# A change to a kernel

A Trainium2 kernel in raw Bass. Each change is traced through the code before it is run; then its result is given, and at the end why.

## The inputs

From the reference program:

~~~python
kernel_name = 'mk_dlrm_tower_d1_rec_r8_37bd3c'
~~~

The reference program's inputs, by name, type and shape:

~~~text
dense_ctx: float32 [512, 16]
ids: int32 [512, 40]
tbl_0: float32 [1250, 64]
tbl_1: float32 [12500, 64]
tbl_2: float32 [12500, 64]
tbl_3: float32 [1250, 64]
tbl_4: float32 [125000, 64]
tbl_5: float32 [12500, 64]
tbl_6: float32 [12500, 64]
tbl_7: float32 [125000, 64]
tbl_8: float32 [1250, 64]
tbl_9: float32 [1000, 64]
tbl_10: float32 [1250, 64]
tbl_11: float32 [1000, 64]
tbl_12: float32 [1250, 64]
tbl_13: float32 [1250, 64]
tbl_14: float32 [1250, 64]
tbl_15: float32 [12500, 64]
tbl_16: float32 [12500, 64]
tbl_17: float32 [1250, 64]
tbl_18: float32 [1250, 64]
tbl_19: float32 [1250, 64]
tbl_20: float32 [1000, 64]
tbl_21: float32 [1000, 64]
tbl_22: float32 [1250, 64]
tbl_23: float32 [1250, 64]
tbl_24: float32 [12500, 64]
tbl_25: float32 [1000, 64]
tbl_26: float32 [125000, 64]
tbl_27: float32 [1250, 64]
tbl_28: float32 [1000, 64]
tbl_29: float32 [1250, 64]
tbl_30: float32 [1250, 64]
tbl_31: float32 [1250, 64]
tbl_32: float32 [1250, 64]
tbl_33: float32 [1000, 64]
tbl_34: float32 [1250, 64]
tbl_35: float32 [1250, 64]
tbl_36: float32 [1000, 64]
tbl_37: float32 [1000, 64]
tbl_38: float32 [1000, 64]
tbl_39: float32 [1000, 64]
W_top1: float32 [796, 512]
b_top1: float32 [512]
W_top2: float32 [512, 256]
b_top2: float32 [256]
W_top3: float32 [256, 1]
L0_rec_param: float32 [64, 780, 64]
~~~

## The kernel

This version passes the check below. Lines that stand in the diff are not repeated here, as marked.

~~~python
import concourse.bass as bass
# ... lines 2 to 17 stand in the diff
V_LAG = 1
H_LAG = 3
# ... lines 20 to 69 stand in the diff
        now = [x for x in SHARES if x[0] <= u][-1]
        shares = dict(zip(("scalar", "tensor", "pool"), now[1:]))
        shares["vector"] = 1 - sum(shares.values())
        for by in owed:
            owed[by] += shares[by] * d["cols"]
        may = [by for by in owed if shares[by] > 0]
        if "tensor" in may and (u - last_sum < SUM_GAP or d["cols"] < BANK or u + SUM_GAP + H_LAG >= len(units)):
            may.remove("tensor")
        if u + 2 >= len(units):
            may = ["vector"]
        d["by"] = max(may, key=lambda by: owed[by])
        owed[d["by"]] -= d["cols"]
        if d["by"] == "tensor":
            last_sum = u
def pairwise_tower_kernel(nc, dense_ctx, ids, tables, param, W_top1, b_top1, W_top2, b_top2, W_top3, out):
# ... lines 85 to 92 stand in the diff
    H1, H2 = W_top2.shape
# ... lines 94 to 103 stand in the diff
        return done_by("pool", u) + done_by("tensor", u)
# ... lines 105 to 147 stand in the diff
        ring = [u for u in range(NU) if units[u]["by"] in by]
# ... lines 149 to 160 stand in the diff
        def ps(name, shape):
            return ctx.enter_context(nc.psum_tensor(name, shape, F32))
        def sem(name):
# ... lines 164 to 196 stand in the diff
        reduced_v = sem("reduced_v")
        summed = sem("summed")
        reduced_h = sem("reduced_h")
        reduced_s = sem("reduced_s")
# ... lines 201 to 207 stand in the diff
        y_done = sem("y_done")
        y_ready = sem("y_ready")
        stored = sem("stored")
        WEIGHTS = 16 * 6
        def slot(u):
            by = units[u]["by"]
            if by in ("pool", "tensor"):
                ring, slots, reduced, n = prod_h, H_SLOTS, reduced_h, prepared(u) - 1
            elif by == "vector":
                ring, slots, reduced, n = prod_v, V_SLOTS, reduced_v, done_by(by, u) - 1
            else:
                ring, slots, reduced, n = prod_s, A_SLOTS, reduced_s, done_by(by, u) - 1
# ... lines 220 to 243 stand in the diff
            sp.dma_start(w2[:], W_top2.rearrange("(m p) n -> p m n", p=P)).then_inc(weights_in, 16)
# ... lines 245 to 252 stand in the diff
        @block.gpsimd
        def _(pool):
            pool.memset(ident[:], 0.0).then_inc(ident_zero, 1)
            pool.wait_ge(ident_zero, 1)
# ... lines 257 to 273 stand in the diff
                    pool.tensor_tensor(p[:, :, 0, :], p[:, :, 0, :], p[:, :, 1, :], ALU.add).then_inc(halved, 1)
# ... lines 275 to 295 stand in the diff
                    pe.wait_ge(dense_in, 16)
                pe.wait_ge(reduced_v, done_by("vector", u))
                if prepared(u):
                    pe.wait_ge(reduced_h, prepared(u))
                if done_by("scalar", u):
                    pe.wait_ge(reduced_s, done_by("scalar", u))
                take_abank()
                for c in range(PER):
# ... lines 304 to 328 stand in the diff
                                         start=(x == 0), stop=(x == M1 - 1))
                if what == "layer3":
                    for x in range(M2):
                        last = pe.matmul(abank[0:1, 0:PB], w3[:, x:x + 1], h2[:, s, x, :],
                                         start=(x == 0), stop=(x == M2 - 1))
                last.then_inc(abank_full, 1)
            def sum_unit(u):
                pe.wait_ge(multiplied, u + 1)
                if summed_unit[0] is not None:
                    pe.wait_ge(reduced_h, prepared(summed_unit[0]))
                summed_unit[0] = u
                v = slot(u)[0].rearrange("p (q k f) -> p k q f", k=SUMS, f=E // SUMS)
                to = vbank[:, 0:units[u]["cols"] // SUMS].rearrange("p (q f) -> p q f", f=E // SUMS)
# ... lines 342 to 394 stand in the diff
                    last = pe.matmul(upsum[2][:, n, 0:PB], w2[:, m, n * P:(n + 1) * P], h1[:, s, m, :],
                                     start=(m == 0), stop=(m == M1 - 1))
                    if m == M1 - 1:
                        last.then_inc(l2_done, 1)
            for n in range(M2):
                pe.wait_ge(h2_ready, n + 1)
                last = pe.matmul(abank[0:1, 0:PB], w3[:, n:n + 1], h2[:, s, n, :], start=(n == 0), stop=(n == M2 - 1))
            last.then_inc(y_done, 1)
        @block.vector
        def _(dve):
            def reduce(u):
                d = units[u]
                ring, n, slots, reduced = slot(u)
                blocks = d["blocks"]
                if d["by"] == "pool":
                    dve.wait_ge(halved, done_by("pool", u))
                    v = ring.rearrange("p (q h f) -> p q h f", h=2, f=E // 2)[:, :, 0, :]
                    v = v.rearrange("p (c q) f -> p c q f", c=blocks)
                elif d["by"] == "tensor":
                    dve.wait_ge(summed, done_by("tensor", u))
                    v = vbank[:, 0:d["cols"] // SUMS].rearrange("p (c q f) -> p c q f", c=blocks, f=E // SUMS)
                else:
# ... lines 417 to 462 stand in the diff
                    act.activation(yT[:, s * PB:(s + 1) * PB], abank[0:1, 0:PB], ACT.Copy).then_inc(abank_free, 1)
            def reduce(u):
                d = units[u]
                ring = slot(u)[0]
                act.wait_ge(multiplied, u + 1)
                for r in range(d["blocks"]):
                    for q in range(d["n"]):
                        at = (r * d["n"] + q) * E
# ... lines 471 to 490 stand in the diff
            act.wait_ge(y_done, 1)
            act.activation(yT[:, s * PB:(s + 1) * PB], abank[0:1, 0:PB], ACT.Copy).then_inc(y_ready, 1)
def kernel(**inputs):
    import numpy as np
    import concourse.bacc as bacc
    from concourse.bass_utils import run_bass_kernel_spmd
    nc = bacc.Bacc("TRN2", target_bir_lowering=False, num_devices=1)
    arrays = {}
    def give(name, a):
        a = np.ascontiguousarray(a)
        arrays[name] = a
        return nc.dram_tensor(name, a.shape, mybir.dt.from_np(a.dtype), kind="ExternalInput").ap()
    named = {n: give(n, inputs[n]) for n in ("dense_ctx", "ids", "W_top2")}
    for n in ("b_top1", "b_top2", "W_top3"):
        named[n] = give(n, np.asarray(inputs[n]).reshape(-1, P).T)
    B, N = inputs["ids"].shape
# ... lines 507 to 527 stand in the diff
    return r.results[0]["out"]
~~~

## The check

Each version is built for the chip and then run in the instruction-level simulator with its race detector on. The run must end, and the outputs must be finite and agree with the reference within bounds. A version can fail by a data race, a semaphore race, a deadlock, NaN or inf, wrong values, a read of memory that it has not written, or a refusal by the build. The simulator fills memory that was never written with NaN and refuses most reads of bytes that still belong to an earlier tile. The race detector takes semaphore waits and drains, with what follows from them, as order. Queue order serves between TensorE's matmuls and transposes, except in the row-tile case below; on another engine it does not order a compute instruction's write after an earlier compute instruction's read, whatever the distance. It also counts as data races, when nothing orders them, two engines on one PSUM bank and 32-partition quadrant, reads included; two matmuls from different row tiles of one tiling mode into one bank and quadrant; and two Pool instructions in which different Q7 cores both read or both write the same 16 partitions, the cores being counted from each operand's start partition. A wait on an engine's compute instruction covers its earlier compute instructions. Most reads of SBUF or PSUM bytes last written under another tensor's name are refused, padding included.

## Change 1, to the kernel above

~~~diff
--- before.py
+++ after.py
@@ -2,16 +2,18 @@
 from concourse import mybir
 from contextlib import ExitStack
 F32 = mybir.dt.float32
+F32R = mybir.dt.float32r
 U32 = mybir.dt.uint32
 ALU = mybir.AluOpType
 ACT = mybir.ActivationFunctionType
 AX_X = mybir.AxisListType.X
 P = 128
 BANK = 512
-PASSES = 1
 U_TILES = 3
 X_SLOTS = 4
-W_SLOTS = 3
+D_SLOTS = 2
+R_SLOTS = 2
+W_SLOTS = 6
 V_SLOTS = 3
 H_SLOTS = 4
 A_SLOTS = 3
@@ -20,50 +22,50 @@
 T_LAG = 2
 SUM_GAP = 4
 SUMS = 8
-TURN_BACK = 6
-GATHER_FROM, GATHER_STEP = 44, 1.6
-SHARES = [(0, 0.24, 0.2, 0.0), (130, 0.17, 0.16, 0.55)]
+AHEAD = 2
+LOW_AFTER = 2
+TURN_FROM, TURN_BACK, TURN_GAP = 24, 8, 3
+COPY_BACK = 5
+GATHER_FIRST, GATHER_BACK = 18, 18
+LAST_FIELDS = 2
+SHARES = [(0, 0.3, 0.15, 0.0), (60, 0.27, 0.14, 0.06), (150, 0.27, 0.14, 0.1)]
+LOW_BY_POOL = 8
 def cut_units(N, E, BB):
-    units, couples = [], []
-    per = BB // PASSES
-    for s in range(PASSES):
-        at_z = 0
-        for k in range(N // 2 - 1, -1, -1):
-            couples.append({"s": s, "k": k, "first": len(units)})
-            chunks = []
-            for half in (0, 1):
-                i = 2 * k + half
-                j, mine = i + 1, []
-                while j < N:
-                    n = min(2 * BANK // E, N - j)
-                    mine.append((half, i, j, n))
-                    j += n
-                chunks.append(mine)
-            for t in range(max(len(c) for c in chunks)):
-                now = [c[t] for c in chunks if t < len(c)]
-                at = {}
-                for half, i, j, n in now:
-                    at[half] = at_z
-                    at_z += n
-                for c in range(s * per, (s + 1) * per):
-                    for half, i, j, n in now:
-                        two = per > 1 and n * E <= BANK
-                        if two and (c - s * per) % 2:
-                            continue
-                        units.append({"s": s, "q": len(couples) - 1, "half": half, "i": i, "j": j, "n": n, "c": c,
-                                      "blocks": 2 if two else 1, "w": (j - 2 * k - 1 - half) * E, "z": at[half],
-                                      "cols": n * E * (2 if two else 1)})
-            couples[-1]["end"] = len(units)
-    return units, couples
+    units, loads = [], []
+    most = 2 * BANK // E
+    parts = [(range(N - 2, LAST_FIELDS - 1, -1), [(0, BB)]),
+             (range(LAST_FIELDS - 1, -1, -1), [(c, BB // 2) for c in range(0, BB, BB // 2)])]
+    at_w = at_z = 0
+    for fields, sets in parts:
+        chunks = []
+        for i in fields:
+            j = i + 1
+            while j < N:
+                n = min(most, N - j)
+                if not chunks or loads[-1]["width"] + n * E > most * E:
+                    loads.append({"at": at_w, "width": 0, "first": None})
+                chunks.append({"i": i, "j": j, "n": n, "load": len(loads) - 1, "w": loads[-1]["width"], "z": at_z})
+                loads[-1]["width"] += n * E
+                at_w += n * E
+                at_z += n
+                j += n
+        for first, count in sets:
+            for chunk in chunks:
+                blocks = min(count, most // chunk["n"])
+                blocks = 4 if blocks >= 4 else 2 if blocks >= 2 else 1
+                for c in range(first, first + count, blocks):
+                    load = loads[chunk["load"]]
+                    load["first"] = len(units) if load["first"] is None else load["first"]
+                    load["end"] = len(units) + 1
+                    units.append(dict(chunk, c=c, blocks=blocks, cols=blocks * chunk["n"] * E))
+    return units, loads
 def pair_order(N, E, BB):
-    units, _ = cut_units(N, E, BB)
     order = {}
-    for d in units:
-        if d["s"] == 0:
-            for q in range(d["n"]):
-                order[d["z"] + q] = (d["i"], d["j"] + q)
+    for d in cut_units(N, E, BB)[0]:
+        for q in range(d["n"]):
+            order[d["z"] + q] = (d["i"], d["j"] + q)
     return [order[at] for at in range(len(order))]
-def share_units(units, E):
+def share_units(units):
     owed = {"scalar": 0.0, "tensor": 0.0, "pool": 0.0, "vector": 0.0}
     last_sum = -SUM_GAP
     for u, d in enumerate(units):
@@ -85,8 +87,8 @@
     B, N = ids.shape
     E = tables[0].shape[1]
     BB = B // P
-    PER = BB // PASSES
-    COUPLES = N // 2
+    HALVES = 2
+    PER = BB // HALVES
     NP = N * (N - 1) // 2
     DC = dense_ctx.shape[1]
     Z = NP + DC
@@ -94,10 +96,13 @@
     G = -(-Z // P)
     M1, M2 = H1 // P, H2 // P
     PB = PER * P
-    assert 2 * E == P and B % (P * PASSES) == 0 and N % 2 == 0
-    units, couples = cut_units(N, E, BB)
-    NU, NQ = len(units), len(couples)
-    share_units(units, E)
+    FIRST = N - 2
+    assert 2 * E == P and BB == 4 and B <= BANK
+    units, loads = cut_units(N, E, BB)
+    NU, NL = len(units), len(loads)
+    share_units(units)
+    begins = [min(u for u in range(NU) if units[u]["i"] == i) for i in range(N - 1)]
+    ends = [max(u for u in range(NU) if units[u]["i"] == i) + 1 for i in range(N - 1)]
     def done_by(engine, u):
         return sum(1 for x in units[:u + 1] if x["by"] == engine)
     def prepared(u):
@@ -105,43 +110,60 @@
     def rows_of(g):
         return min(P, Z - g * P)
     def group_end(s, g):
-        return max(u for u in range(NU) if units[u]["s"] == s and units[u]["z"] + DC < (g + 1) * P)
-    def width(q):
-        return (N - 1 - 2 * couples[q]["k"]) * E
+        return max(u for u in range(NU) if units[u]["c"] < (s + 1) * PER and units[u]["c"] + units[u]["blocks"] > s * PER
+                   and units[u]["z"] + DC < (g + 1) * P)
+    EARLY = sum(1 for g in range(G) if group_end(0, g) < begins[LAST_FIELDS - 1])
+    LATE = list(range(EARLY, G))
     bank_at = {}
     taken_up = set()
     def place(u, what):
         while u in taken_up:
             u += 1
         taken_up.add(u)
-        bank_at[min(u, NU)] = bank_at.get(min(u, NU), []) + [what]
+        bank_at[u] = bank_at.get(u, []) + [what]
         return u + 1
-    for q in range(1, NQ):
-        back = 0 if q < COUPLES // 2 else TURN_BACK
-        place(max(couples[q]["first"] - back, couples[q - 1]["first"] + (1 if back else 0)), ("x", q, 0))
-    LATE = []
-    for s in range(PASSES):
-        at = 0
-        for g in range(G):
-            at = max(at, group_end(s, g) + 8)
-            if s + 1 == PASSES and at >= NU - 8:
-                LATE.append(g)
-            else:
-                at = place(at, ("group", s, g))
-        if s + 1 < PASSES:
-            for m in range(M1):
-                at = place(at + 3, ("layer1", s, m))
-            at += 4
-            for m in range(M2):
-                at = place(at + 4, ("layer2", s, m))
-            place(at + 6, ("layer3", s, 0))
+    for i in range(FIRST - 1, -1, -1):
+        if i > TURN_FROM:
+            bank_at.setdefault(begins[i], []).extend([("x", i, 0), ("x_low", i, 0)])
+            taken_up.add(begins[i])
         else:
-            assert LATE and LATE[0] > 0
-            for m in range(M1):
-                at = place(at, ("part", s, m))
-    bank_order = [("x", 0, 0)] + [e for u in range(NU + 1) for e in bank_at.get(u, [])]
+            at = max(begins[i] - TURN_BACK, begins[i + 1] + 1)
+            at = place(at, ("x", i, 0))
+            place(min(at - 1 + TURN_GAP, begins[i] - 1), ("x_low", i, 0))
+    steps = sorted((u, n) for u in bank_at for n in range(len(bank_at[u])))
+    for (u, n), (v, m) in zip(steps, steps[1:]):
+        if bank_at[u][n][0] == "x":
+            assert bank_at[v][m] == ("x_low", bank_at[u][n][1], 0)
+            taken_up.update(range(u, v + 1))
+    at = [0, 0]
+    for g in range(EARLY):
+        for s in range(HALVES):
+            at[s] = place(max(at[s], group_end(s, g) + 8), ("group", s, g))
+    after = max(at)
+    for s in range(HALVES):
+        for m in range(M1):
+            after = place(after, ("part", s, m))
+    assert after < group_end(0, G - 1)
+    after = 0
+    for g in LATE:
+        after = place(max(after, group_end(0, g) + 3), ("group", 0, g))
+    for m in range(M1):
+        after = place(after, ("layer1", 0, m))
+    for m in range(M2):
+        after = place(after + 1, ("layer2", 0, m))
+    place(after + 1, ("layer3", 0, 0))
+    for u in [u for u in bank_at if u > NU]:
+        bank_at.setdefault(NU, []).extend(bank_at.pop(u))
+    bank_order = [("x", FIRST, 0), ("x_low", FIRST, 0)] + [e for u in range(NU + 1) for e in bank_at.get(u, [])]
     bank_count = {e: n + 1 for n, e in enumerate(bank_order)}
     EVENTS = len(bank_order)
+    split_at = {}
+    for w in range(AHEAD, NL):
+        first = loads[w - AHEAD]["first"]
+        split_at.setdefault(("high", first), []).append(w)
+        split_at.setdefault(("low", min(first + LOW_AFTER, loads[w]["first"] - 1)), []).append(w)
+    def splits_by(pool, w):
+        return sum(1 for x in range(w + 1) if (x >= LOW_BY_POOL) == pool)
     sum_at = {u + T_LAG: u for u in range(NU) if units[u]["by"] == "tensor"}
     reduce_at = {}
     for by, lag, slots in ((("vector",), V_LAG, V_SLOTS), (("pool", "tensor"), H_LAG, H_SLOTS)):
@@ -149,12 +171,17 @@
         for n, u in enumerate(ring):
             after = min(u + lag, ring[n + slots] - 1) if n + slots < len(ring) else u + lag
             reduce_at.setdefault(min(after, NU - 1), []).append(u)
-    gathers = [(q, f, c) for q in range(NQ) for f in (2 * couples[q]["k"] + 1, 2 * couples[q]["k"])
-               for c in range(couples[q]["s"] * PER, (couples[q]["s"] + 1) * PER)]
-    early = N * PER
+    load_at, copy_at = {}, {}
+    for l in range(R_SLOTS, NL):
+        free = [u for (what, u), now in split_at.items() if what == "low" and l - R_SLOTS in now]
+        load_at.setdefault(max([0] + free), []).append(l)
+    for u in range(NU):
+        for what, i, _ in bank_at.get(u, []):
+            if what == "x":
+                copy_at.setdefault(u if i > TURN_FROM else max(u - COPY_BACK, begins[min(i + 2, FIRST)]), []).append(i)
     gather_at = {}
-    for n in range(early, len(gathers)):
-        gather_at.setdefault(min(int(GATHER_FROM + (n - early) * GATHER_STEP), NU - 1), []).append(n)
+    for f in range(N - 1 - GATHER_FIRST, -1, -1):
+        gather_at.setdefault(max(begins[f] - TURN_BACK - GATHER_BACK, 0), []).append(f)
     with ExitStack() as ctx:
         def sb(name, shape, dt=F32):
             return ctx.enter_context(nc.sbuf_tensor(name, shape, dt))
@@ -164,33 +191,40 @@
             return ctx.enter_context(nc.semaphore(name))
         rows_id = sb("rows_id", [P, BB, N], ids.dtype)
         emb = sb("emb", [P, BB, N, E])
-        xT = sb("xT", [P, X_SLOTS, PB])
-        w = sb("w", [P, W_SLOTS, (N - 1) * E])
+        twice = sb("twice", [P, D_SLOTS, BB, 2, E])
+        xT = sb("xT", [P, X_SLOTS, 2, B], F32R)
+        w_raw = sb("w_raw", [P, R_SLOTS, 2 * BANK])
+        w = sb("w", [P, W_SLOTS, 2 * BANK], F32R)
         prod_v = sb("prod_v", [P, V_SLOTS, 2 * BANK])
         prod_h = sb("prod_h", [P, H_SLOTS, 2 * BANK])
         prod_s = sb("prod_s", [P, A_SLOTS, 2 * BANK])
         z = sb("z", [P, BB, Z])
-        zT = sb("zT", [P, PASSES, G, PB])
+        zT = sb("zT", [P, HALVES, G, PB])
         w1 = sb("w1", [P, G, H1])
         w2 = sb("w2", [P, M1, H2])
         w3 = sb("w3", [P, M2])
         b1 = sb("b1", [P, M1])
         b2 = sb("b2", [P, M2])
-        h1 = sb("h1", [P, PASSES, M1, PB])
-        h2 = sb("h2", [P, PASSES, M2, PB])
+        h1 = sb("h1", [P, HALVES, M1, PB])
+        h2 = sb("h2", [P, HALVES, M2, PB])
         yT = sb("yT", [1, B])
         ident = sb("ident", [P, P])
+        minus = sb("minus", [P, P], F32R)
         upsum = [ps(f"upsum{t}", [P, 2, BANK]) for t in range(U_TILES)]
         abank = ps("abank", [P, BANK])
         vbank = ps("vbank", [P, BANK])
         ids_in = sem("ids_in")
         weights_in = sem("weights_in")
         dense_in = sem("dense_in")
-        gathered = [sem(f"gathered{q}") for q in range(NQ)]
-        w_in = [sem(f"w_in{t}") for t in range(W_SLOTS)]
+        gathered = [sem(f"gathered{f}") for f in range(N)]
+        copied = [sem(f"copied{s}") for s in range(D_SLOTS)]
+        raw_in = [sem(f"raw_in{s}") for s in range(R_SLOTS)]
         ident_zero = sem("ident_zero")
         ident_ready = sem("ident_ready")
-        x_ready = sem("x_ready")
+        minus_ready = sem("minus_ready")
+        high_ready = sem("high_ready")
+        low_by_v = sem("low_by_v")
+        low_by_p = sem("low_by_p")
         u_ready = sem("u_ready")
         multiplied = sem("multiplied")
         halved = sem("halved")
@@ -201,7 +235,6 @@
         abank_full = sem("abank_full")
         abank_free = sem("abank_free")
         l1_done = sem("l1_done")
-        h1_sum = sem("h1_sum")
         h1_ready = sem("h1_ready")
         l2_done = sem("l2_done")
         h2_ready = sem("h2_ready")
@@ -220,24 +253,38 @@
             return ring[:, n % slots, 0:units[u]["cols"]], n, slots, reduced
         def u_view(u):
             d = units[u]
-            if d["blocks"] == 2:
-                return upsum[u % U_TILES][:, :, 0:d["n"] * E]
-            return upsum[u % U_TILES][:].rearrange("p q w -> p (q w)")[:, 0:d["cols"]]
+            tile = upsum[u % U_TILES][:].rearrange("p q w -> p (q w)").rearrange("p (c w) -> p c w", c=d["blocks"])
+            return tile[:, :, 0:d["n"] * E]
         def z_view(u):
             d = units[u]
             return z[:, d["c"]:d["c"] + d["blocks"], DC + d["z"]:DC + d["z"] + d["n"]]
+        def wait_low(eng, l):
+            eng.wait_ge(low_by_p if l >= LOW_BY_POOL else low_by_v, splits_by(l >= LOW_BY_POOL, l))
+        def make_low(eng, l, done):
+            eng.wait_ge(high_ready, l + 1)
+            part = w[E:2 * E, l % W_SLOTS, 0:loads[l]["width"]]
+            eng.tensor_tensor(part, w_raw[E:2 * E, l % R_SLOTS, 0:loads[l]["width"]], part.bitcast(F32),
+                              ALU.subtract).then_inc(done, 1)
         block = ctx.enter_context(nc.Block())
         @block.sync
         def _(sp):
             sp.dma_start(rows_id[:], ids.rearrange("(c p) f -> p c f", p=P)).then_inc(ids_in, 16)
-            def load(q):
-                if q >= W_SLOTS:
-                    sp.wait_ge(u_ready, couples[q - W_SLOTS]["end"])
-                k = couples[q]["k"]
-                at = sum(N - 1 - 2 * x for x in range(COUPLES - 1, k, -1)) * E
-                sp.dma_start(w[:, q % W_SLOTS, 0:width(q)], param[:, at:at + width(q)]).then_inc(w_in[q % W_SLOTS], 16)
-            for q in range(W_SLOTS):
-                load(q)
+            def load(l):
+                if l >= R_SLOTS:
+                    wait_low(sp, l - R_SLOTS)
+                at, width = loads[l]["at"], loads[l]["width"]
+                for half in (0, E):
+                    sp.dma_start(w_raw[half:half + E, l % R_SLOTS, 0:width],
+                                 param[:, at:at + width]).then_inc(raw_in[l % R_SLOTS], 16)
+            def copy(i):
+                sp.wait_ge(gathered[i], 16 * BB)
+                n = FIRST - i
+                if n >= D_SLOTS:
+                    sp.wait_ge(abank_full, bank_count[("x", i + D_SLOTS, 0)])
+                for t in (0, 1):
+                    sp.dma_start(twice[:, n % D_SLOTS, :, t, :], emb[:, :, i, :]).then_inc(copied[n % D_SLOTS], 16)
+            for l in range(R_SLOTS):
+                load(l)
             sp.dma_start(z[:, :, 0:DC], dense_ctx.rearrange("(c p) d -> p c d", p=P)).then_inc(dense_in, 16)
             sp.dma_start(w1[:, 0:G - 1, :], W_top1[0:(G - 1) * P, :].rearrange("(g p) n -> p g n", p=P)).then_inc(weights_in, 16)
             sp.dma_start(w1[0:rows_of(G - 1), G - 1, :], W_top1[(G - 1) * P:Z, :]).then_inc(weights_in, 16)
@@ -245,8 +292,12 @@
             sp.dma_start(w3[:], W_top3).then_inc(weights_in, 16)
             sp.dma_start(b1[:], b_top1).then_inc(weights_in, 16)
             sp.dma_start(b2[:], b_top2).then_inc(weights_in, 16)
-            for q in range(W_SLOTS, NQ):
-                load(q)
+            copy(FIRST)
+            for u in range(NU):
+                for l in load_at.get(u, []):
+                    load(l)
+                for i in copy_at.get(u, []):
+                    copy(i)
             sp.wait_ge(y_ready, 1)
             sp.dma_start(out.rearrange("b o -> o b"), yT[:]).then_inc(stored, 16)
             sp.wait_ge(stored, 16)
@@ -257,17 +308,20 @@
             pool.affine_select(out=ident[:], in_=ident[:], compare_op=ALU.not_equal, fill=1.0, base=0,
                                pattern=[[-1, P]], channel_multiplier=1).then_inc(ident_ready, 1)
             pool.wait_ge(ids_in, 16)
-            def gather(n):
-                q, f, c = gathers[n]
-                pool.indirect_dma_start(
-                    emb[:, c, f, :], None, tables[f],
-                    bass.IndirectOffsetOnAxis(ap=rows_id[:, c, f:f + 1].bitcast(U32), axis=0),
-                ).then_inc(gathered[q], 16)
-            for n in range(early):
-                gather(n)
+            def gather(f):
+                for c in range(BB):
+                    pool.indirect_dma_start(
+                        emb[:, c, f, :], None, tables[f],
+                        bass.IndirectOffsetOnAxis(ap=rows_id[:, c, f:f + 1].bitcast(U32), axis=0),
+                    ).then_inc(gathered[f], 16)
+            for f in range(N - 1, N - 1 - GATHER_FIRST, -1):
+                gather(f)
             for u in range(NU):
-                for n in gather_at.get(u, []):
-                    gather(n)
+                for f in gather_at.get(u, []):
+                    gather(f)
+                for l in split_at.get(("low", u), []):
+                    if l >= LOW_BY_POOL:
+                        make_low(pool, l, low_by_p)
                 if units[u]["by"] == "pool":
                     pool.wait_ge(multiplied, u + 1)
                     p = slot(u)[0].rearrange("p (q h f) -> p q h f", h=2, f=E // 2)
@@ -275,21 +329,25 @@
         @block.tensor
         def _(pe):
             pe.wait_ge(ident_ready, 1)
-            sums = [0]
             events = [0]
             summed_unit = [None]
             def take_abank():
                 if events[0]:
                     pe.wait_ge(abank_free, events[0])
                 events[0] += 1
-            def turn_x(q):
-                s, k = couples[q]["s"], couples[q]["k"]
-                pe.wait_ge(gathered[q], 16 * 2 * PER)
+            def turn_x(i):
+                n = FIRST - i
+                pe.wait_ge(copied[n % D_SLOTS], 32 * (n // D_SLOTS + 1))
                 take_abank()
-                for c in range(PER):
-                    last = pe.transpose(abank[:, c * P:(c + 1) * P],
-                                        emb[:, s * PER + c, 2 * k:2 * k + 2, :].rearrange("p i e -> p (i e)"), ident[:])
+                for c in range(BB):
+                    last = pe.transpose(abank[:, c * P:(c + 1) * P], twice[:, n % D_SLOTS, c].rearrange("p t e -> p (t e)"), ident[:])
                 last.then_inc(abank_full, 1)
+            def turn_x_low(i):
+                if i == FIRST:
+                    pe.wait_ge(minus_ready, 1)
+                take_abank()
+                pe.matmul(abank[:], minus[:], xT[:, i % X_SLOTS, 0, :], start=False, stop=True,
+                          skip_group_check=True).then_inc(abank_full, 1)
             def turn_group(s, g):
                 u = group_end(s, g)
                 if g == 0:
@@ -304,25 +362,31 @@
                     last = pe.transpose(abank[0:rows_of(g), c * P:(c + 1) * P],
                                         z[:, s * PER + c, g * P:g * P + rows_of(g)], ident[:])
                 last.then_inc(abank_full, 1)
-            def layer1(to, s, m, groups):
-                for g in groups:
+            def layer1_late(to, s, m):
+                pe.matmul(to, ident[:], h1[:, s, m, :], start=True, stop=False)
+                for g in LATE:
                     last = pe.matmul(to, w1[0:rows_of(g), g, m * P:(m + 1) * P], zT[0:rows_of(g), s, g, :],
-                                     start=(g == groups[0]), stop=(g == groups[-1]))
+                                     start=False, stop=(g == LATE[-1]))
                 return last
             def fill_abank(what, s, m):
                 if what == "x":
                     turn_x(s)
                     return
+                if what == "x_low":
+                    turn_x_low(s)
+                    return
                 if what == "group":
                     turn_group(s, m)
                     return
-                if what in ("layer1", "part"):
+                if what == "part" and (s, m) == (0, 0):
                     pe.wait_ge(weights_in, WEIGHTS)
                 take_abank()
+                if what == "part":
+                    for g in range(EARLY):
+                        last = pe.matmul(abank[:, 0:PB], w1[:, g, m * P:(m + 1) * P], zT[:, s, g, :],
+                                         start=(g == 0), stop=(g == EARLY - 1))
                 if what == "layer1":
-                    last = layer1(abank[:, 0:PB], s, m, list(range(G)))
-                if what == "part":
-                    last = layer1(abank[:, 0:PB], s, m, list(range(LATE[0])))
+                    last = layer1_late(abank[:, 0:PB], s, m)
                 if what == "layer2":
                     for x in range(M1):
                         last = pe.matmul(abank[:, 0:PB], w2[:, x, m * P:(m + 1) * P], h1[:, s, x, :],
@@ -342,53 +406,39 @@
                 for k in range(SUMS):
                     last = pe.matmul(to, ident[:], v[:, k, :, :], start=(k == 0), stop=(k == SUMS - 1))
                 last.then_inc(summed, 1)
-            def begin(u):
+            turn_x(FIRST)
+            turn_x_low(FIRST)
+            for u in range(NU):
                 d = units[u]
-                if u == couples[d["q"]]["first"]:
-                    pe.wait_ge(abank_free, bank_count[("x", d["q"], 0)])
-                    pe.wait_ge(w_in[d["q"] % W_SLOTS], 16 * (d["q"] // W_SLOTS + 1))
+                for what, s, m in bank_at.get(u, []):
+                    fill_abank(what, s, m)
+                if u == begins[d["i"]]:
+                    pe.wait_ge(abank_free, bank_count[("x_low", d["i"], 0)])
+                if u == loads[d["load"]]["first"]:
+                    wait_low(pe, d["load"])
                 if u >= U_TILES:
                     pe.wait_ge(multiplied, u - U_TILES + 1)
-            def fill(u, bank):
-                d = units[u]
-                rows = slice(d["half"] * E, (d["half"] + 1) * E)
-                if d["blocks"] == 2:
-                    c, lo, hi = d["c"] + bank, 0, d["n"] * E
-                else:
-                    c, lo, hi = d["c"], bank * BANK, min((bank + 1) * BANK, d["cols"])
-                last = None
-                if hi > lo:
-                    last = pe.matmul(upsum[u % U_TILES][:, bank, 0:hi - lo],
-                                     xT[rows, d["q"] % X_SLOTS, (c % PER) * P:(c % PER + 1) * P],
-                                     w[rows, d["q"] % W_SLOTS, d["w"] + lo:d["w"] + hi], start=True, stop=True)
-                if bank == (1 if d["cols"] > BANK or d["blocks"] == 2 else 0):
-                    last.then_inc(u_ready, 1)
-            turn_x(0)
-            u = 0
-            while u < NU:
-                both = (u + 1 < NU and units[u + 1]["q"] == units[u]["q"] and units[u + 1]["half"] != units[u]["half"])
-                now = [u, u + 1] if both else [u]
-                for v in now:
-                    for what, s, m in bank_at.get(v, []):
-                        fill_abank(what, s, m)
-                for bank in (0, 1):
-                    for v in now:
-                        if bank == 0:
-                            begin(v)
-                        fill(v, bank)
-                for v in now:
-                    if v in sum_at:
-                        sum_unit(sum_at[v])
-                u += len(now)
+                view = u_view(u)
+                width = d["n"] * E
+                for c in range(d["blocks"]):
+                    for lo in range(0, width, BANK):
+                        hi = min(lo + BANK, width)
+                        rhs = w[:, d["load"] % W_SLOTS, d["w"] + lo:d["w"] + hi]
+                        for part in (0, 1):
+                            x = xT[:, d["i"] % X_SLOTS, part, (d["c"] + c) * P:(d["c"] + c + 1) * P]
+                            last = pe.matmul(view[:, c, lo:hi], x, rhs, start=(part == 0), stop=(part == 1))
+                last.then_inc(u_ready, 1)
+                if u in sum_at:
+                    sum_unit(sum_at[u])
             for what, s, m in bank_at.get(NU, []):
                 fill_abank(what, s, m)
-            s = PASSES - 1
+            s = HALVES - 1
             for g in LATE:
                 turn_group(s, g)
             pe.wait_ge(abank_free, events[0])
             pe.wait_ge(multiplied, NU)
             for m in range(M1):
-                layer1(upsum[m // 2][:, m % 2, 0:PB], s, m, LATE).then_inc(l1_done, 1)
+                layer1_late(upsum[m // 2][:, m % 2, 0:PB], s, m).then_inc(l1_done, 1)
             for m in range(M1):
                 pe.wait_ge(h1_ready, m + 1)
                 for n in range(M2):
@@ -417,46 +467,47 @@
                     dve.wait_ge(multiplied, u + 1)
                     v = ring.rearrange("p (c q f) -> p c q f", c=blocks, f=E)
                 dve.tensor_reduce(z_view(u), v, AX_X, ALU.add).then_inc(reduced, 1)
+            for l in range(min(AHEAD, LOW_BY_POOL)):
+                make_low(dve, l, low_by_v)
+            dve.wait_ge(gathered[N - 1], 16 * BB)
             for u in range(NU):
                 d = units[u]
+                for l in split_at.get(("low", u), []):
+                    if l < LOW_BY_POOL:
+                        make_low(dve, l, low_by_v)
                 ring, n, slots, reduced = slot(u)
                 if n >= slots:
                     dve.wait_ge(reduced, n - slots + 1)
                 dve.wait_ge(u_ready, u + 1)
                 f = emb[:, d["c"]:d["c"] + d["blocks"], d["j"]:d["j"] + d["n"], :].rearrange("p c j f -> p c (j f)")
-                if d["blocks"] == 2:
-                    to = ring.rearrange("p (c w) -> p c w", c=2)
-                else:
-                    to, f = ring, f[:, 0, :]
-                dve.tensor_tensor(to, u_view(u), f, ALU.mult).then_inc(multiplied, 1)
+                dve.tensor_tensor(ring.rearrange("p (c w) -> p c w", c=d["blocks"]), u_view(u), f,
+                                  ALU.mult).then_inc(multiplied, 1)
                 for x in reduce_at.get(u, []):
                     reduce(x)
-            s = PASSES - 1
-            dve.wait_ge(abank_free, bank_count[("part", s, M1 - 1)])
-            for m in range(M1):
-                dve.wait_ge(l1_done, m + 1)
-                dve.tensor_tensor(h1[:, s, m, :], upsum[m // 2][:, m % 2, 0:PB], h1[:, s, m, :], ALU.add).then_inc(h1_sum, 1)
         @block.scalar
         def _(act):
             events = [0]
+            def make_high(l):
+                act.wait_ge(raw_in[l % R_SLOTS], 32 * (l // R_SLOTS + 1))
+                if l >= W_SLOTS:
+                    act.wait_ge(u_ready, loads[l - W_SLOTS]["end"])
+                act.activation(w[:, l % W_SLOTS, 0:loads[l]["width"]], w_raw[:, l % R_SLOTS, 0:loads[l]["width"]],
+                               ACT.Copy).then_inc(high_ready, 1)
             def empty_abank(what, s, m):
                 events[0] += 1
+                if what == "x" and s + X_SLOTS <= FIRST:
+                    act.wait_ge(u_ready, ends[s + X_SLOTS])
+                act.wait_ge(abank_full, events[0])
                 if what == "x":
-                    q = s
-                    if q >= X_SLOTS:
-                        act.wait_ge(u_ready, couples[q - X_SLOTS]["end"])
-                    act.wait_ge(abank_full, events[0])
-                    act.activation(xT[:, q % X_SLOTS, :], abank[:, 0:PB], ACT.Copy).then_inc(abank_free, 1)
-                    return
-                if what in ("layer1", "part") and m == 0:
-                    act.wait_ge(weights_in, WEIGHTS)
-                act.wait_ge(abank_full, events[0])
+                    act.activation(xT[:, s % X_SLOTS, 0, :], abank[:], ACT.Copy).then_inc(abank_free, 1)
+                if what == "x_low":
+                    act.activation(xT[:, s % X_SLOTS, 1, :], abank[:], ACT.Copy).then_inc(abank_free, 1)
                 if what == "group":
                     act.activation(zT[0:rows_of(m), s, m, :], abank[0:rows_of(m), 0:PB], ACT.Copy).then_inc(abank_free, 1)
                 if what == "part":
                     act.activation(h1[:, s, m, :], abank[:, 0:PB], ACT.Identity, bias=b1[:, m:m + 1]).then_inc(abank_free, 1)
                 if what == "layer1":
-                    act.activation(h1[:, s, m, :], abank[:, 0:PB], ACT.Relu, bias=b1[:, m:m + 1]).then_inc(abank_free, 1)
+                    act.activation(h1[:, s, m, :], abank[:, 0:PB], ACT.Relu).then_inc(abank_free, 1)
                 if what == "layer2":
                     act.activation(h2[:, s, m, :], abank[:, 0:PB], ACT.Relu, bias=b2[:, m:m + 1]).then_inc(abank_free, 1)
                 if what == "layer3":
@@ -471,20 +522,27 @@
                         last = act.activation(ring[:, at:at + E], ring[:, at:at + E], ACT.Copy,
                                               accum_out=z[:, d["c"] + r, DC + d["z"] + q:DC + d["z"] + q + 1])
                 last.then_inc(reduced_s, 1)
-            empty_abank("x", 0, 0)
+            act.wait_ge(ident_ready, 1)
+            act.activation(minus[:], ident[:], ACT.Copy, scale=-1.0).then_inc(minus_ready, 1)
+            for l in range(AHEAD):
+                make_high(l)
+            empty_abank("x", FIRST, 0)
+            empty_abank("x_low", FIRST, 0)
             for u in range(NU):
+                for l in split_at.get(("high", u), []):
+                    make_high(l)
                 for what, s, m in bank_at.get(u, []):
                     empty_abank(what, s, m)
                 if units[u]["by"] == "scalar":
                     reduce(u)
             for what, s, m in bank_at.get(NU, []):
                 empty_abank(what, s, m)
-            s = PASSES - 1
+            s = HALVES - 1
             for g in LATE:
                 empty_abank("group", s, g)
             for m in range(M1):
-                act.wait_ge(h1_sum, m + 1)
-                act.activation(h1[:, s, m, :], h1[:, s, m, :], ACT.Relu).then_inc(h1_ready, 1)
+                act.wait_ge(l1_done, m + 1)
+                act.activation(h1[:, s, m, :], upsum[m // 2][:, m % 2, 0:PB], ACT.Relu).then_inc(h1_ready, 1)
             for n in range(M2):
                 act.wait_ge(l2_done, n + 1)
                 act.activation(h2[:, s, n, :], upsum[2][:, n, 0:PB], ACT.Relu, bias=b2[:, n:n + 1]).then_inc(h2_ready, 1)
@@ -507,21 +565,11 @@
     E = inputs["tbl_0"].shape[1]
     NP = N * (N - 1) // 2
     tables = [give(f"tbl_{f}", inputs[f"tbl_{f}"]) for f in range(N)]
-    def pair(i, j):
-        return i * (N - 1) - i * (i - 1) // 2 + j - i - 1
+    order = [i * (N - 1) - i * (i - 1) // 2 + j - i - 1 for i, j in pair_order(N, E, B // P)]
     w1 = np.asarray(inputs["W_top1"])
-    order = [pair(i, j) for i, j in pair_order(N, E, B // P)]
     named["W_top1"] = give("W_top1", np.concatenate([w1[NP:], w1[:NP][order]], axis=0))
     by_e = np.asarray(inputs["L0_rec_param"]).transpose(2, 1, 0)
-    parts = []
-    for k in range(N // 2 - 1, -1, -1):
-        part = np.zeros((2, E, N - 1 - 2 * k, E), by_e.dtype)
-        for half in (0, 1):
-            i = 2 * k + half
-            for j in range(i + 1, N):
-                part[half, :, j - i - 1, :] = by_e[:, pair(i, j), :]
-        parts.append(part.reshape(2 * E, -1))
-    param = give("param", np.concatenate(parts, axis=1))
+    param = give("param", by_e[:, order, :].reshape(E, -1))
     out = nc.dram_tensor("out", (B, 1), F32, kind="ExternalOutput").ap()
     pairwise_tower_kernel(nc, tables=tables, param=param, out=out, **named)
     r = run_bass_kernel_spmd(nc, [arrays], core_ids=[0])
~~~

### Trace

1. The diff, in order.
 - Constants: F32R, AHEAD, D_SLOTS, R_SLOTS, W_SLOTS 6, and new turning and share numbers.
 - `cut_units` and `pair_order`: units get 1, 2 or 4 blocks, and `loads` of at most 1024 columns replace couples.
 - Schedule: `bank_at` gains "x_low"; `split_at`, `load_at` and `copy_at` are new, and `gather_at` now goes by field.
 - Memory: `twice`, `xT` [P,4,2,B] F32R, `w_raw`, `w` F32R, `minus`.
 - Semaphores: `copied`, `raw_in`, `minus_ready`, `high_ready`, `low_by_v`, `low_by_p`; `gathered` is now per field; `h1_sum` and `x_ready` go.
 - SP: loads in two halves, and copies of each field twice. Pool: gathers by field and some low splits.
 - PE: `turn_x`, new `turn_x_low`, `layer1_late`, the unit loop. DVE: low splits, one gather wait, no h1 sum. ACT: `make_high`, `minus`, both x copies.
 - Host: `param` becomes [E, NP*E] in pair order.

2. Weight loading. Load l goes by two DMAs into rows 0:64 and 64:128 of `w_raw[l % 2]`, each adding 16 to one `raw_in`. ACT waits `32 * (l // R_SLOTS + 1)`: 32 for l=0 and l=1, 64 for l=2. Can increments of l=2 help meet l=0's wait? Load 2 first does `wait_low(sp, 0)`. That low part waits `high_ready >= 1`, which ACT raises after its `raw_in` wait. The old transfer is therefore complete and both of its readers are finished. This closes reuse of `w_raw`.

3. The split. ACT writes `w` on 128 partitions; `make_low` then replaces rows 64:128 by `w_raw - w`. Both SBUF inputs start at partition 64, so the two-quadrant hazard of Vector instructions does not arise. `part.bitcast(F32)` stays within tensor `w`. The PE waits `wait_low` at the load's first unit: low_by_v reaches l+1 for l<8, and low_by_p reaches l-7 afterwards. ACT overwrites slot l%6 only after `u_ready` reaches `loads[l - W_SLOTS]["end"]`. For Pool, every `make_low` has the same start partition 64, and no other Pool instruction touches `w` or `w_raw`, so there is no core mismatch on these bytes.

4. Does the load schedule lock? A high at u is made before the bank events of u. Its raw load l is issued at the low step of l-2, which is at most `loads[l-2]["first"] - 1`, one unit before the high of l. For l=2 and l=3 the step is 0, because `[0] + free` has an empty `free`. The low at u needs earlier units only, plus the high that ACT has reached. No cycle appears.

5. Copies into `twice`. For FIRST, n=0; the next fields have n=1 and n=2. The copy with n=2 waits `abank_full >= bank_count[("x", i + 2, 0)]`, so the old transposes have read the slot. PE waits `32 * (n // 2 + 1)`, and both previous DMAs of the slot were waited for before that transpose. SP waits `gathered[i]` to 64, the full count of four gathers. DVE waits only `gathered[N-1]` directly; does it read other fields early? A unit of i reads j > i. PE has already turned each such j up to FIRST through SP's wait and `copied`, and `u_ready` carries that order. Closed.

6. `xT` slots. Field i writes slot i%4 after `ends[i + 4]` in `u_ready`. The first four fields skip the wait. `turn_x_low` reads part 0 after `take_abank`, which waits the `abank_free` that ACT raised when it wrote part 0. PE also waits the "x_low" count before the field's first unit. The order is sound; the values are examined in step 8.

7. The unit matmuls. With blocks=4, each block is 256 columns wide, so c=0 and c=1 share a bank. Group c=0 runs part 0 with `start=True` and part 1 with `start=False`, then finishes. The next block's start clears the bits of the bank but not the data, and block 0 is not accumulated further. With blocks=2, each block has its own bank; with blocks=1, `lo` steps by 512 and stays within a bank. Contraction is over 128 rows: two copies of x against high w and low w. The product is thus x_part times (high + low), summed over two x parts. It is right only if part 0 + part 1 equals x for every column.

8. `turn_x_low`. The bank first receives four transposes: `pe.transpose(abank[:, c * P:(c + 1) * P], ...)` for c=0..3, in columns 0:128, 128:256, 256:384 and 384:512. Then `pe.matmul(abank[:], minus[:], xT[:, i % X_SLOTS, 0, :], start=False, stop=True, skip_group_check=True)` means to add minus the rounded x to the x left there. Does the bank add in all 512 columns?
 The Trainium skill, on PSUM, says that a matmul with the first flag clears the written-bits of the whole 2 KiB bank on the quadrants it writes, and sets only its own columns. A matmul without the flag adds where the bit is set and overwrites where it is clear. It describes four transposes packed into one bank, all carrying the first flag, as harmless because nothing accumulates. Here something does accumulate.

9. By hand for FIRST, with transposes that start their own groups:
 - after c=0, bits set: 0:128;
 - after c=1, bits set: 128:256 only;
 - after c=2: 256:384 only;
 - after c=3: 384:512 only, while the data of all four blocks remain.
 ACT reads the bank into `xT[..., 0, :]`, which changes no bit. The matmul then adds in 384:512, giving x - high, the intended small remainder. In 0:384 it overwrites, giving -high. `xT[..., 1, :]` therefore holds -high for blocks 0, 1 and 2.
 The calls print no start argument. Only a transpose without the first flag would escape this; but then it too could add onto old bank contents, and the passing code reuses `abank` for transposes after other transposes, with no clearing in between.

10. Effect. For block c<3 the unit's sum is high times w plus (-high) times w, which is zero. DVE multiplies zero by the gathered embedding, and the pair entries of z for three of four row blocks become zero. A middle field and field 0 repeat the same four transposes, so no later field is spared. Every such byte is written and finite; `skip_group_check=True` silences the check that might have objected. Output rows 0:384 lose all pair features.

11. Remaining places. `layer1_late` starts with `ident` times `h1` and then adds the LATE groups, with one group open per bank; ACT overwrites `h1` after `abank_full` or `l1_done`. The bias tile b1 is read by ACT after an `abank_full` that follows PE's `weights_in` wait. `minus` is written after `ident_ready` and read after `minus_ready`. The matmul pair of `turn_x_low` is F32R on both sides, and the `ident` times `h1` pair is F32 on both. The asserts on placement depend on N and are not worked out here. Space is not totalled here either.

12. Weighing. Waits and slots close in steps 2 to 6, and no race or lock was found. The fault of steps 8 to 10 occurs on every schedule, and its result is finite: outputs for three of the four row blocks lack the pair terms. The forecast is wrong values; the remaining doubt is the start flag inside `pe.transpose` and the placement asserts.

Verdict before the run: it gives wrong values (chance of passing: 10 in 100).

### Result

The version failed with a data race.

~~~text
RaceCondition: Serialization hazard (Pool instruction with Q7 core 4 reading SBUF partitions 64-79 then Pool instruction with Q7 core 0 reading SBUF partitions 64-79): the earlier instruction completes at semaphore $130 >= 64 and engine Pool has only waited for $130 >= 0 when the current instruction issues; two Q7 cores both reading, or both writing, the same 16 SBUF partitions at the same time can corrupt data and hang the Pool engine (seen on trn2 hardware). Make the Pool engine wait for the earlier instruction's completion before it issues the current one.
Earlier instruction:
I-570 :  PL DMACopy out=[dt.float32@emb_set+9408:[[10240, 128], [1, 64]]] in=[dt.float32@tbl_27_set:[[64, 1250], [1, 64]], dt.uint32@rows_id_set+147:[[160, 128], [1, 1]], R[Pool_last_index_568]] queue=qPoolDynamic mode=Copy oob_is_err=True cce_op=AluOpType.bypass single_packet=False ant_dge_precooked=False  update:S[gathered27]+=16
Current instruction:
I-644 :  PL TensorTensor wait:S[high_ready]>=9 out=[dt.float32r@w_set+395264:[[6144, 64], [1, 896]]] in=[dt.float32@w_raw_set+131072:[[2048, 64], [1, 896]], dt.float32@w_set+395264:[[6144, 64], [1, 896]]] op=AluOpType.subtract  update:S[low_by_p]++1
~~~

## Trying a fix

The message pairs two Pool reads of partitions 64-79. I-570 is the gather of field 27: `rows_id_set+147` is 3 * 40 + 27, so c=3. Its offsets start at partition 0, so core 4 reads 64-79. I-644 is `make_low` for l=8: it waits `high_ready` for 9, and `w_set+395264` is 64 * 6144 + 2 * 1024, slot 2 at partition 64. Counted from there, core 0 reads 64-79. Pool waits for no `gathered27`, though completion needs 64. Change 1's row slice `E:2 * E` sets this off; step 3 compared only `w` and `w_raw`. A repair must keep cores on their own partitions or wait for every outstanding gather. Both halves of `w_raw` and `twice` are equal, so the low part can use rows 0:64. No other printed Pool operand starts off partition 0.

~~~diff
--- before.py
+++ after.py
@@ -263,6 +263,6 @@
         def make_low(eng, l, done):
             eng.wait_ge(high_ready, l + 1)
-            part = w[E:2 * E, l % W_SLOTS, 0:loads[l]["width"]]
-            eng.tensor_tensor(part, w_raw[E:2 * E, l % R_SLOTS, 0:loads[l]["width"]], part.bitcast(F32),
+            part = w[0:E, l % W_SLOTS, 0:loads[l]["width"]]
+            eng.tensor_tensor(part, w_raw[0:E, l % R_SLOTS, 0:loads[l]["width"]], part.bitcast(F32),
                               ALU.subtract).then_inc(done, 1)
         block = ctx.enter_context(nc.Block())
~~~

All three operands now start at partition 0, so core k serves partitions 16k to 16k+15, as in the gathers and in the `halved` adds. Low and high rows only trade places, and the contraction over equal copies of x keeps its sum. Counts, waits and space stay. The remaining risk is step 9: if `pe.transpose` clears the bank's bits each time, `turn_x_low` still gives wrong values, which the race may have hidden. Chance of passing: 64 in 100.

The patched version gave wrong values.

~~~text
output 0 (512, 1): relative error 9.490e-02 (under 2e-2 is asked for); farthest at (25, 0): 0.1002136766910553 for 0.06829272210597992
~~~

### A second try, on top of the first

The run shows that the first fault is gone and that values, hidden behind it, are wrong: 9.490e-02 against 2e-2, farthest at row 25, in block 0. Step 9 fits. Each `pe.transpose` into `abank` likely clears the bits of the whole bank and sets only its own 128 columns. After four, bits stand in 384:512 alone; `turn_x_low`, with `start=False`, adds there and overwrites 0:384 with -high. The units of blocks 0 to 2 then cancel. A repair must bring x and minus the rounded x into one group per block. `turn_x_low` can rebuild x by `twice` times `ident` with `start=True`, then add `minus`, and finish each block before the next clears the bits. That reads `twice` later, so the copy must wait for "x_low".

~~~diff
--- before.py
+++ after.py
@@ -281,5 +281,5 @@
                 n = FIRST - i
                 if n >= D_SLOTS:
-                    sp.wait_ge(abank_full, bank_count[("x", i + D_SLOTS, 0)])
+                    sp.wait_ge(abank_full, bank_count[("x_low", i + D_SLOTS, 0)])
                 for t in (0, 1):
                     sp.dma_start(twice[:, n % D_SLOTS, :, t, :], emb[:, :, i, :]).then_inc(copied[n % D_SLOTS], 16)
@@ -347,6 +347,10 @@
                     pe.wait_ge(minus_ready, 1)
                 take_abank()
-                pe.matmul(abank[:], minus[:], xT[:, i % X_SLOTS, 0, :], start=False, stop=True,
-                          skip_group_check=True).then_inc(abank_full, 1)
+                for c in range(BB):
+                    to = abank[:, c * P:(c + 1) * P]
+                    pe.matmul(to, twice[:, (FIRST - i) % D_SLOTS, c].rearrange("p t e -> p (t e)"), ident[:],
+                              start=True, stop=False)
+                    last = pe.matmul(to, minus[:], xT[:, i % X_SLOTS, 0, c * P:(c + 1) * P], start=False, stop=True)
+                last.then_inc(abank_full, 1)
             def turn_group(s, g):
                 u = group_end(s, g)
~~~

Each block now holds x - high whatever bits the transposes left, and a later start clears only bits of finished groups, so `skip_group_check` can go. `take_abank` still orders these writes after the read of part 0. The longer hold on `twice` should not lock: "x_low" of field i+2 stands no later than `begins[i + 2]`, and the copy of field i is scheduled no earlier. Remaining risks are F32 and F32R in one group and another value fault. Chance of passing: 82 in 100.

The patched version passed the check.

The run confirms that the patch to `turn_x_low` cures the wrong values, and no further race was reported; the patched version was not run on a chip. It gives up the one 512-column matmul for four pairs, rebuilds x a second time, and holds `twice` until "x_low". Two uses of "A repair must" are too strong: DVE could have taken the low splits, and one group over the bank, `start=True` on its first matmul alone, would also add. The first use is also too weak: with the split at partition 64, a wait for the gathers alone leaves out the halving adds before it and the next gather or add after it, which start at partition 0 and need an order too.

## Why change 1 failed

The rule for the race is the check's: Q7 cores are counted from each operand's start partition, whatever tensor is named. Before the change, the printed Pool instructions all started at partition 0, so each core kept its own partitions. The message says that such a pair can corrupt data and hang the Pool engine on trn2, and the Trainium skill on GPSIMD says that consecutive Pool instructions are no barrier between cores.

For the wrong values the rule is the one in step 8: a start clears the bits of the whole bank, so a matmul without a start adds only in columns whose bits are still set; an open group does not keep them through another group's start in that bank and quadrant.

The trace in hindsight. Step 3 went wrong. It closed the Pool splits with "no other Pool instruction touches `w` or `w_raw`, so there is no core mismatch on these bytes". The rule counts partitions, not bytes or tensors. Setting `w_raw[E:2 * E, ...]` beside `rows_id[:, c, f:f + 1]` shows starts 64 and 0 on one engine. The halving add on `p[:, :, 0, :]` also starts at 0, so it was a likely further partner. Step 12's "no race" fell with step 3.

Steps 8 to 10 hold: the first try's run gave the finite wrong values they forecast. The message names one row, in block 0, and the start flag inside `pe.transpose` is not printed, so the count of three wrong blocks is step 9's inference and not shown by the run.

To carry over. When a Pool instruction is added or a start partition changes, compare the partitions and core numbers of each operand with those of every other Pool instruction, gathers included, whatever tensors they name. Where different cores both read or both write the same 16 partitions, look for a Pool-side order from the earlier one's completion. When a matmul adds to a PSUM bank, list which columns still have their bits set after each start in that bank.
